# A change to a kernel

A Trainium2 kernel in raw Bass. Each change is traced through the code before it is run; then its result is given, and at the end why.

## The inputs

From the reference program:

~~~python
kernel_name = 'mk_seq_preln_d1_jaxref_r4_92ee07'
_drawn_inputs = setup_inputs
def setup_inputs(seed: int=0):
    np.random.seed(seed)
    _w = jnp.asarray
    def _L0_attn_setup():
        import jax, jax.numpy as jnp
        import numpy as np
        B, L, IN_DIM = (4, 512, 256)
        H, D = (16, 64)
        OUT_DIM = 256
        key = jax.random.key(seed)
        k1, k2, k3 = jax.random.split(key, 3)
        inputs = jax.random.normal(k1, (B, L, IN_DIM), dtype=jnp.float32)
        W_qkv = jax.random.normal(k2, (IN_DIM, 3 * H * D), dtype=jnp.float32) * IN_DIM ** (-0.5)
        W_out = jax.random.normal(k3, (H * D, OUT_DIM), dtype=jnp.float32) * (H * D) ** (-0.5)
        return {'inputs': inputs, 'W_qkv': W_qkv, 'W_out': W_out}
    _L0_attn_in = _L0_attn_setup()
    def _L0_ffn_setup():
        import jax, jax.numpy as jnp
        import numpy as np
        ALPHA = 1.0
        key = jax.random.key(seed)
        ks = jax.random.split(key, 7)
        B, S, IN, OUT = (8, 2048, 256, 256)
        RANK, DDIM, UDIM = (4, 100, 50)
        return {'hidden_states': jax.random.normal(ks[0], (B, S, IN), dtype=jnp.float32), 'W': jax.random.normal(ks[1], (OUT, IN), dtype=jnp.float32) * 0.02, 'b': jax.random.normal(ks[2], (OUT,), dtype=jnp.float32) * 0.02, 'lora_down': jax.random.normal(ks[3], (RANK, DDIM), dtype=jnp.float32) * 0.1, 'lora_up': jax.random.normal(ks[4], (UDIM, RANK), dtype=jnp.float32) * 0.1, 'down_aux': jax.random.normal(ks[5], (DDIM, IN), dtype=jnp.float32) * 0.03, 'up_aux': jax.random.normal(ks[6], (OUT, UDIM), dtype=jnp.float32) * 0.03}
    _L0_ffn_in = _L0_ffn_setup()
    _d = {'L0_attn_inputs': _L0_attn_in['inputs'], 'L0_attn_W_qkv': _L0_attn_in['W_qkv'], 'L0_attn_W_out': _L0_attn_in['W_out'], 'L0_ffn_W': _L0_ffn_in['W'], 'L0_ffn_b': _L0_ffn_in['b'], 'L0_ffn_lora_down': _L0_ffn_in['lora_down'], 'L0_ffn_lora_up': _L0_ffn_in['lora_up'], 'L0_ffn_down_aux': _L0_ffn_in['down_aux'], 'L0_ffn_up_aux': _L0_ffn_in['up_aux']}
    _x0 = _d['L0_attn_inputs']
    _d['L0_attn_inputs'] = jax.random.normal(jax.random.fold_in(jax.random.key(seed), 1), (2, 2048, 256), dtype=_x0.dtype)
    del _x0
    return _d
def setup_inputs(seed=0):
    import zlib
    import numpy as np
    out = dict(_drawn_inputs(seed))
    spreads = {}
    factors = {'L0_ffn_b': 2.939,
     'L0_ffn_lora_down': 3.004,
     'L0_ffn_lora_up': 3.341,
     'L0_ffn_down_aux': 3.105,
     'L0_ffn_up_aux': 3.089}
    for name, (base, spread) in spreads.items():
        noise = np.random.default_rng([zlib.crc32(name.encode()), seed]).standard_normal(out[name].shape)
        drawn = base * np.exp(spread * noise) if base else spread * noise
        out[name] = jnp.asarray(drawn.astype(out[name].dtype))
    for name, factor in factors.items():
        out[name] = (out[name] * factor).astype(out[name].dtype)
    return out
~~~

## The kernel

This version passes the check below. Parts that the changes do not touch are left out, as marked.

~~~python
from contextlib import ExitStack
import concourse.bass as bass
from concourse import mybir
P = 128
F32 = mybir.dt.float32
F32R = mybir.dt.float32r
BF16 = mybir.dt.bfloat16
ALU = mybir.AluOpType
ACT = mybir.ActivationFunctionType
AX = mybir.AxisListType
HEADS = 16
TILE = 512
NB = TILE // P
# ... lines 14 to 16 left out
LOADS = 2
PARTS = 4
# ... lines 19 to 70 left out
def project_qkv(nc, x, w_qkv, q_t, k_t, v, consts, lead, L):
# ... lines 72 to 74 left out
    tiles = tokens // TILE
    QK = 2 * hd // P
# ... lines 77 to 82 left out
    assert GROUPS % BANKS == 0 and HALF % STAGES == 0 and tiles % 2 == 0 and BANKS % 2 == 0
    D = P // 2
    KB = L // P
    PIECE = L // LOADS
    PIECE_TILES = PIECE // TILE
# ... lines 88 to 90 left out
    K_GROUP = QK // 2
    LOADED_AT, CAST_AT, CHUNKS_FROM = 14, 6, 11
    chunk_at, diff_at, after = {}, {}, (0, 0)
    for p in range(LOADS):
        T, g = max((PIECE_TILES * (p + 1), CHUNKS_FROM), after)
        for k in range(CH):
            if chunks[k][0] * P // PIECE == p:
                chunk_at[T, g] = k
                T, g = (T, g + 2) if g + 2 < GROUPS else (T + 1, 1)
        after = (T, g)
    TURN_AT = after
    PLACE_AT = (after[0] + 1, 2)
    assert TURN_AT < (tiles - 1, 0) and PIECE_TILES * LOADS < tiles
    ctx = ExitStack()
    with ctx:
        sb = lambda name, shape, dt=F32: ctx.enter_context(nc.sbuf_tensor("a_" + name, shape, dt))
        sem = lambda name: ctx.enter_context(nc.semaphore("a_" + name))
# ... lines 108 to 125 left out
        raw, shift, part_max = lead["raw"], lead["shift"], lead["part_max"]
        neg_max, max_high, max_low = lead["neg_max"], lead["max_high"], lead["max_low"]
        w_loaded = [sem(f"w_loaded{p}") for p in range(W_PARTS)]
        constants = sem("constants")
        w_hi_ready = sem("w_hi_ready")
        w_lo_ready = sem("w_lo_ready")
        x_loaded = [sem(f"x_loaded{u}") for u in range(2)]
        stats_done = sem("stats_done")
        var_ready = sem("var_ready")
        root_ready = sem("root_ready")
        normalised = sem("normalised")
        transposed = sem("transposed")
        xt_hi_ready = sem("xt_hi_ready")
        xt_lo_ready = sem("xt_lo_ready")
        projected = sem("projected")
        emptied = [sem("emptied_a"), sem("emptied_d")]
        stored = lead["stored"]
        def sink(T, g):
            if g < QK:
                dst, row = (q_t, g) if g < QK // 2 else (k_t, g - QK // 2)
                return dst[row * P:(row + 1) * P, bass.ds(T * TILE, TILE)]
            nb, half = divmod(g - QK, VH)
            return v[bass.ds(T * TILE + nb * P, P), half * TILE:(half + 1) * TILE]
        with nc.Block() as block:
            @block.sync
            def _(sp):
                x_t = x.rearrange("(t n p) c -> t p n c", p=P, n=NB)
                sp.dma_start(x_in[0][:], x_t[0]).then_inc(x_loaded[0], 16)
                w_rows = w_qkv.rearrange("(c p) n -> p c n", p=P)
                for p in range(W_PARTS):
                    sp.dma_start(w_raw[:, :, w_cols(p)], w_rows[:, :, w_cols(p)]).then_inc(w_loaded[p], 16)
                    if p == 1:
                        sp.dma_start(x_in[1][:], x_t[1]).then_inc(x_loaded[1], 16)
                def wait_stored(T, g):
                    sp.wait_ge(stored[g % 2][(g // 2) % STAGES], 16 * (T * (HALF // STAGES) + (g // 2) // STAGES + 1) + 1)
                def load_first_piece(p):
                    for T in range(PIECE_TILES * p, PIECE_TILES * (p + 1)):
                        wait_stored(T, 0)
# ... lines 164 to 169 stand in the diff
                            wait_stored(T, g)
                    src = v[0:L, 0:P].rearrange("(j p) c -> p j c", p=P)
                    sp.dma_start(lead["v_in"][:], src).then_inc(lead["v_loaded"], 16)
                def place_first_max():
                    sp.wait_ge(lead["max_rows_ready"], 1)
                    sp.wait_ge(lead["shift_cleared"], 1)
                    for h in range(2):
                        for i, rows in enumerate((max_high, max_low)):
                            sp.dma_start(shift[h * D + i:h * D + i + 1, :].rearrange("o (b i) -> o b i", i=P),
                                         rows[h * KB:(h + 1) * KB, :]).then_inc(lead["max_placed"], 16)
                def tile(T, u, ahead):
                    for g in range(GROUPS):
                        e, s = g % 2, (g // 2) % STAGES
# ... lines 183 to 188 stand in the diff
                            place_first_max()
                        sp.wait_ge(emptied[e], T * HALF + g // 2 + 1 + BANKS // 2)
                        sp.dma_start(sink(T, g), stage[e][s][:]).then_inc(stored[e][s], 16)
                        if ahead and g == 4:
                            sp.wait_ge(normalised, T + 1)
                            rows = x[bass.ds((T + 2) * TILE, TILE), :].rearrange("(n p) c -> p n c", p=P)
                            sp.dma_start(x_in[u][:], rows).then_inc(x_loaded[u], 16)
                for T in range(tiles):
                    tile(T, T % 2, T + 2 < tiles)
                lead["all_stored"] = 16 * (tiles * HALF // STAGES) + 1
            @block.tensor
            def _(pe):
                pe.sem_inc(projected, 2 * GROUPS)
                def transposes(T, u):
                    pe.wait_ge(normalised, T + 1)
                    for c in range(C):
                        for n in range(NB):
                            last = nc.tensor.transpose(turned[:, c, n * P:(n + 1) * P],
                                                       x_norm[u][:, n, c * P:(c + 1) * P], consts["ident"][:])
                    last.then_inc(transposed, 1)
                def group(T, u, g, first=False):
                    if first and g % NB == 0 and g <= QK:
                        pe.wait_ge(w_lo_ready, g // NB + 1 if g < QK else W_PARTS)
                    pe.wait_ge(emptied[g % 2], T * HALF + g // 2 + 1)
                    out = made[:, g % BANKS, :]
                    k = 0
                    for c in range(C):
                        for a, b in (("hi", "hi"), ("lo", "hi"), ("hi", "lo")):
                            w = (w_hi if a == "hi" else w_lo)
                            xt = (xt_hi if b == "hi" else xt_lo)[u]
                            if g < QK:
                                lhs, rhs = w[:, c, g * P:(g + 1) * P], xt[:, c, :]
                            else:
                                nb, half = divmod(g - QK, VH)
                                lhs = xt[:, c, nb * P:(nb + 1) * P]
                                rhs = w[:, c, 2 * hd + half * TILE:2 * hd + (half + 1) * TILE]
# ... lines 225 to 227 left out
                def chunk_products(k):
# ... lines 229 to 232 left out
                    pe.wait_ge(lead["split_hi"], 2 * (ib * P // PIECE + 1))
# ... lines 234 to 260 left out
                for T in range(tiles):
                    tile(T, T % 2, T + 1 < tiles, T == 0)
            def empty(eng, e, T, g):
                s = (g // 2) % STAGES
                eng.wait_ge(projected, T * GROUPS + g + 1 + 2 * GROUPS)
                eng.wait_ge(stored[e][s], (T * (HALF // STAGES) + (g // 2) // STAGES) * 16 + 1)
# ... lines 267 to 269 left out
            def _(act):
                act.sem_inc(emptied[0], BANKS // 2)
                for s in range(STAGES):
                    act.sem_inc(stored[0][s], 1)
# ... lines 274 to 283 left out
                def split_first(p, which):
                    cols = slice(p * PIECE, (p + 1) * PIECE)
                    act.wait_ge(lead["raw_loaded"][p], 32)
                    nc.scalar.copy((q_hi if which else k_hi)[:, cols], raw[:, p, which, :]).then_inc(lead["split_hi"], 1)
                def tile(T, u, ahead, first=False):
                    for g in range(0, GROUPS, 2):
# ... lines 290 to 292 left out
                        for p in range(LOADS):
                            for which in range(2):
                                if (T, g) == (PIECE_TILES * (p + 1), CAST_AT + 2 * which):
# ... lines 296 to 305 left out
                for T in range(tiles):
                    tile(T, T % 2, T + 1 < tiles, T == 0)
            @block.vector
            def _(dve):
                dve.sem_inc(emptied[1], BANKS // 2)
                for s in range(STAGES):
                    dve.sem_inc(stored[1][s], 1)
# ... lines 313 to 381 left out
                for T in range(tiles):
                    tile(T, T % 2, T + 1 < tiles, T // 2 + 1 if T % 2 == 0 else T // 2 + 2, T == 0)
            @block.gpsimd
            def _(pool):
                make_constants(nc, pool, consts, constants)
                nc.gpsimd.memset(shift[:], 0.0).then_inc(lead["shift_cleared"], 1)
                for p in range(LOADS):
                    for which in range(2):
                        pool.wait_ge(lead["split_hi"], 2 * p + which + 1)
                        for half in range(PIECE_TILES):
                            part = slice(p * PIECE + half * TILE, p * PIECE + (half + 1) * TILE)
                            lo, hi = (q_lo, q_hi) if which else (k_lo, k_hi)
                            nc.gpsimd.tensor_tensor(lo[:, part], raw[:, p, which, half * TILE:(half + 1) * TILE],
                                                    halves(hi[:, part]), ALU.subtract).then_inc(lead["split_lo"], 1)
def plan_chunks(chunks, nb, tiles, first_late):
# ... lines 397 to 404 left out
    for t in range(tiles):
        for s in range(0, nb * (t + 1), 2):
            i, last = s // 2, t == tiles - 1
# ... lines 408 to 421 left out
def attention(nc, q_t, k_t, v, o_t, r_t, w_out, batches, scale, consts, lead, tail):
    hd, tokens = q_t.shape
    L = tokens // batches
    D = hd // HEADS
    assert 2 * D == P and batches == 2
    PAIRS = HEADS // 2
    TI = L // TILE
    KB = L // P
    PIECE = L // LOADS
    units = [(t, j) for t in range(TI) for j in range(NB * (t + 1))]
    U = len(units)
# ... lines 433 to 438 left out
    plan = plan_chunks(chunks, NB, TI, PIECE // P)
    order = [k for at in plan for here in at for k in here]
    turn_of = {k: n for n, k in enumerate(order)}
    LAST_CHUNK_PAIR = max(i for i, at in enumerate(plan) if any(at))
    DIAG = NB * TI
    LAST_ITEM = 2 * PAIRS - 1
    RING = 3
    starts = {NB * t * (t + 1) // 2: t for t in range(TI)}
    def late_tile(n, s, previous):
        t = starts.get(s)
        if t is None or (t == 0 and not previous):
            return []
        return [(n, t - 1)] if t else [(n - 1, TI - 1)]
    def ring_uses(following):
        uses = []
        for s in range(0, U, 2):
            if following:
                uses += [("chunk", k) for here in plan[s // 2] for k in here]
                if s // 2 == LAST_CHUNK_PAIR:
                    uses.append(("turn", 0))
            if s in starts:
                uses.append(("denom", (starts[s] - 1) % TI))
        return uses
    ring_banks, at = {}, 0
    for use in ring_uses(True):
        size = 2 if use[0] == "chunk" else 1
        ring_banks[use] = [(at + i) % RING for i in range(size)]
        at += size
    def ring_order(following):
        last = {}
        for use in ring_uses(True):
            for i, bank in enumerate(ring_banks[use]):
                last[bank] = (use, i, -1)
        before = {}
        for use in ring_uses(following):
            before[use] = [last[bank] for bank in ring_banks[use]]
            for i, bank in enumerate(ring_banks[use]):
                last[bank] = (use, i, 0)
# ... lines 477 to 486 stand in the diff
    freed, pool_done, dve_before, sum_pool_read, sum_ready = {}, {}, {}, {}, {}
    pool_adds = dve_ops = 0
    for n in range(2 * PAIRS):
        for s, (t, j) in enumerate(units):
            if dve_adds(n, s) and j == first_dve(n, t) < NB * t:
                freed[n, s] = ("dve", dve_ops + 1)
            elif dve_adds(n, s):
                dve_before[n, s] = dve_ops
                dve_ops += 1
                freed[n, s] = ("dve", dve_ops)
                full = first_dve(n, t) < NB * t
                if full and j == NB * t + NB - 1:
                    dve_ops += 1
                if t and (j == NB * t + NB - 1 if full else j == NB * t):
                    sum_pool_read[n, t] = dve_ops
                sum_ready[n, t] = dve_ops
            elif j:
                pool_adds += 1
                freed[n, s] = ("pool", pool_adds)
                if j == 1:
                    freed[n, s - 1] = ("pool", pool_adds)
                pool_done[n, t] = pool_adds
    AHEAD = 2
    PR = 8
    LOS = 2 * TI
    assert U % PR == 0 and U % 2 == 0 and LOS == len(LO_SLOTS)
    head = lambda h: slice(h * D, (h + 1) * D)
    late_keys = lambda h, side: consts["late_keys"][head(h), side + 1 - h, :]
    early_queries = lambda h, side: consts["early_queries"][head(h), side + 1 - h, :]
    ctx = ExitStack()
    with ctx:
        sb = lambda name, shape, dt=F32: ctx.enter_context(nc.sbuf_tensor("b_" + name, shape, dt))
        ps = lambda name, shape: ctx.enter_context(nc.psum_tensor("b_" + name, shape, F32))
        sem = lambda name: ctx.enter_context(nc.semaphore("b_" + name))
        tail["dve_ops"] = dve_ops
        split = [lead["split"], sb("split1", [P, 4, L], F32R)]
        k_hi, k_lo, q_hi, q_lo = ([split[u][:, i, :] for u in range(2)] for i in range(4))
        shift = [lead["shift"], sb("shift1", [P, L], BF16)]
        v_in = [lead["v_in"], sb("v_in1", [P, KB, P])]
        raw = [lead["raw"][:, i, :, :] for i in range(LOADS)]
        probs = [sb(f"probs{i}", [P, 2, TILE]) for i in range(PR)]
        sum_pool = sb("sum_pool", [P, 2, TILE])
        o_raw, o_norm, recip, sum_dve = tail["o_raw"], tail["o_norm"], tail["recip"], tail["sum_dve"]
        den_row, den_spread, recip_spread = tail["den_row"], tail["den_spread"], tail["recip_spread"]
        KC = hd // P
# ... lines 532 to 538 stand in the diff
        ring = ps("ring", [P, RING, TILE])
        o_acc = ps("o_acc", [P, TILE])
        raw_loaded = lead["raw_loaded"]
        v_loaded = [lead["v_loaded"], sem("v_loaded1")]
        shift_cleared = lead["shift_cleared"]
        split_hi, split_lo = lead["split_hi"], lead["split_lo"]
        chunk_made, chunk_reduced = lead["chunk_made"], lead["chunk_reduced"]
        neg_max_ready, max_turned, max_rows_ready = lead["neg_max_ready"], lead["max_turned"], lead["max_rows_ready"]
        max_placed = [lead["max_placed"], sem("max_placed1")]
        scores_made = sem("scores_made")
        exp_done = sem("exp_done")
        pv_done = sem("pv_done")
        pool_added = sem("pool_added")
        o_copied, o_ready, o_stored = tail["o_copied"], tail["o_ready"], tail["o_stored"]
        dve_added, denom_made = tail["dve_added"], tail["denom_made"]
        den_copied, den_moved, inverted = tail["den_copied"], tail["den_moved"], tail["inverted"]
        inverse_stored, recip_loaded = tail["inverse_stored"], tail["recip_loaded"]
        wo_loaded = sem("wo_loaded")
        def split_diff(eng, vec, m, u, i):
            part, which = divmod(i, 2)
            p, half = divmod(part, TI // LOADS)
            cols = slice(part * TILE, (part + 1) * TILE)
            inner = slice(half * TILE, (half + 1) * TILE)
            lo, hi = (q_lo, q_hi) if which else (k_lo, k_hi)
            eng.wait_ge(split_hi, m * 2 * LOADS + 2 * p + which + 1)
            vec.tensor_tensor(lo[u][:, cols], raw[p][:, which, inner], halves(hi[u][:, cols]),
                              ALU.subtract).then_inc(split_lo, 1)
        with nc.Block() as block:
            @block.sync
            def _(sp):
                def load_piece(item, p):
                    pair, b = item
                    cols = slice(b * L + p * PIECE, b * L + (p + 1) * PIECE)
                    for i, src in enumerate((k_t, q_t)):
                        sp.dma_start(raw[p][:, i, :], src[bass.ds(pair * P, P), cols]).then_inc(raw_loaded[p], 16)
                def load_v(item):
                    pair, b = item
                    src = v[b * L:(b + 1) * L, bass.ds(pair * P, P)].rearrange("(j p) c -> p j c", p=P)
                    sp.dma_start(v_in[b][:], src).then_inc(v_loaded[b], 16)
                def store_o(n, item, t):
                    pair, b = item
                    wait_apart(sp, o_ready, n * TI + t + 1 + 2, o_stored, 1)
                    cols = slice(b * L + t * TILE, b * L + (t + 1) * TILE)
                    sp.dma_start(o_t[bass.ds(pair * P, P), cols], o_norm[:]).then_inc(o_stored, 16)
                def invert(n, t):
                    wait_apart(sp, den_copied, n * TI + t + 2, o_stored, 1)
# ... lines 585 to 588 left out
                    wait_apart(sp, inverted, n * TI + t + 1, o_stored, 1)
                    sp.dma_start(r_t[t].rearrange("h (p i) -> p h i", i=NB), recip_spread[:]).then_inc(inverse_stored, 16)
                    wait_apart(sp, inverse_stored, (n * TI + t + 1) * 16, o_stored, 1)
# ... lines 592 to 594 left out
                def load_first_o(first, past):
                    sp.wait_ge(split_lo, LOS * (LAST_ITEM + 1))
                    sp.wait_ge(o_stored, 16 * TI * LAST_ITEM + 1)
# ... lines 598 to 602 left out
                    sp.dma_start(tail["o_in"][1][:], o_t[:, TILE:2 * TILE].rearrange("(k p) t -> p k t", p=P)
                                 ).then_inc(tail["o_loaded"][1], 16)
                def place_max(m, u):
                    wait_apart(sp, max_rows_ready, m + 1, shift_cleared, 2)
                    for h in range(2):
                        for i, rows in enumerate((max_high, max_low)):
                            sp.dma_start(shift[u][h * D + i:h * D + i + 1, :].rearrange("o (b i) -> o b i", i=P),
                                         rows[h * KB:(h + 1) * KB, :]).then_inc(max_placed[u], 16)
                def item(pair, u, following, second, previous=True):
                    n = pair * 2 + u
                    nxt = (pair + u, 1 - u)
                    if following:
                        wait_apart(sp, pv_done, n * U + 1 + PR, o_stored, 1)
                        load_v(nxt)
                    if previous:
                        invert(n - 1, TI - 1)
                        store_o(n - 1, (pair - 1 + u, 1 - u), TI - 1)
                    if not following:
                        load_first_o(0, 2)
                    invert(n, 0)
                    store_o(n, (pair, u), 0)
                    for p in range(LOADS):
                        if second:
                            wait_apart(sp, split_lo, (n + 1) * LOS + (p + 1) * (LOS // LOADS), o_stored, 1)
                            load_piece((pair + 1, u), p)
                        if not following:
                            if p == 0:
                                load_first_o(2, PARTS)
                            else:
                                load_second_o()
                        invert(n, p + 1)
                        store_o(n, (pair, u), p + 1)
                    if following:
                        place_max(n + 1, 1 - u)
                sp.sem_inc(o_stored, 1)
# ... lines 638 to 645 stand in the diff
            @block.tensor
            def _(pe):
                def score_unit(n, u, s):
                    t, j = units[s]
                    if s == 0:
                        pe.wait_ge(split_lo, n * LOS + LOS)
                        pe.wait_ge(max_placed[u], (n - u) * 32 + 64)
                    pe.wait_ge(exp_done, n * U + s + 1)
                    off = off_of(t, j)
                    lo = min(off, TILE - 2 * P)
                    queries = slice(t * TILE + lo, (t + 1) * TILE)
                    keys = slice(j * P, (j + 1) * P)
                    diagonal = j >= NB * t
                    for h in range(2):
                        nc.tensor.matmul(scores[s % 2][:, h, lo:TILE], consts["first_rows"][head(h), :],
                                         shift[u][head(h), queries], start=True, stop=False)
                    for term, (a, b) in enumerate(((k_hi, q_hi), (k_hi, q_lo), (k_lo, q_hi))):
                        for h in range(2):
                            last = nc.tensor.matmul(scores[s % 2][:, h, lo:TILE], a[u][head(h), keys],
                                                    b[u][head(h), queries], start=False,
                                                    stop=(term == 2 and not diagonal))
                    if diagonal:
                        for side in range(2):
                            cols = slice(off + side * D, off + (side + 1) * D)
                            for h in range(2):
                                last = nc.tensor.matmul(scores[s % 2][:, h, cols], late_keys(h, side),
                                                        consts["pick"][head(h), :], start=False, stop=(side == 1))
                    last.then_inc(scores_made, 1)
                def ring_free(n, before):
                    for (kind, which), i, back in before:
                        if kind == "chunk":
                            pe.wait_ge(chunk_reduced, (n + 1 + back) * 2 * CH + 2 * turn_of[which] + i + 1)
                        elif kind == "turn":
                            pe.wait_ge(max_rows_ready, n + 2 + back)
                        else:
                            pe.wait_ge(den_copied, (n + back) * TI + which + 2 - (TI if which == TI - 1 else 0))
# ... lines 682 to 697 left out
                def chunk(m, u, k):
                    pe.wait_ge(split_hi, m * 2 * LOADS + 2 * (chunks[k][0] * P // PIECE + 1))
# ... lines 700 to 706 left out
                def pv_unit(n, u, s):
# ... lines 708 to 711 left out
                    if j == 0:
                        pe.wait_ge(o_copied, n * TI + t + 1)
                    pe.wait_ge(exp_done, n * U + s + 1 + 2)
# ... lines 715 to 728 left out
                def item(pair, u, following, previous=True):
                    n = pair * 2 + u
                    for s in range(0, U, 2):
                        places = plan[s // 2] if following else ((), (), ())
                        assert s + AHEAD < U or not any(places)
                        for e in range(2):
                            ahead = s + e + AHEAD
                            if ahead < U:
# ... lines 737 to 739 left out
                            elif following:
                                score_unit(n + 1, 1 - u, ahead - U)
# ... lines 742 to 752 left out
                for n in range(2 * PAIRS):
                    item(n // 2, n % 2, n < LAST_ITEM, n > 0)
            @block.scalar
            def _(act):
                def split_copy(u, p, which, loads):
                    cols = slice(p * PIECE, (p + 1) * PIECE)
                    if which == 0:
                        act.wait_ge(raw_loaded[p], loads)
                        nc.scalar.copy(k_hi[u][:, cols], raw[p][:, 0, :]).then_inc(split_hi, 1)
                    else:
                        nc.scalar.copy(q_hi[u][:, cols], raw[p][:, 1, :]).then_inc(split_hi, 1)
                def exponentials(n, s):
                    t, j = units[s]
                    off = off_of(t, j)
                    act.wait_ge(scores_made, n * U + s + 1)
                    act.wait_ge(pv_done, n * U + s + 1)
                    if (n, s) >= (0, PR):
                        adder, count = freed[(n, s - PR) if s >= PR else (n - 1, s - PR + U)]
                        act.wait_ge(dve_added if adder == "dve" else pool_added, count)
                    nc.scalar.activation(probs[s % PR][:, :, off:], scores[s % 2][:, :, off:], ACT.Exp,
                                         scale=scale).then_inc(exp_done, 1)
                def copy_o(n, t):
                    slot = [s for s, (a, _) in enumerate(units) if a == t][-1]
                    act.wait_ge(pv_done, n * U + slot + 1 + PR)
                    act.wait_ge(o_ready, n * TI + t + 1)
                    nc.scalar.copy(o_raw[t % 2][:], o_acc[:]).then_inc(o_copied, 1)
                def weights_high(i):
                    ks = wo_halves[i]
                    act.wait_ge(wo_loaded, 16)
                    act.wait_ge(scores_made, LAST_ITEM * U)
                    nc.scalar.copy(tail["wo_hi"][:, ks, :], consts["wo_raw"][:, ks, :]).then_inc(tail["w_hi_ready"], 1)
                def first_high(p):
                    act.wait_ge(tail["first_loaded"][p], 16)
                    act.wait_ge(scores_made, LAST_ITEM * U)
                    nc.scalar.copy(tail["o_hi"][:, parts[p], :], tail["o_in"][0][:, parts[p], :]).then_inc(tail["o_hi_ready"], 1)
                def copy_denominators(n, t):
                    act.wait_ge(denom_made, n * TI + t + 1)
                    act.wait_ge(den_moved, (n * TI + t) * 64 + 1)
                    denom = ring[:, ring_banks["denom", t][0], 0:DEN]
                    nc.scalar.copy(den_row[:], denom).then_inc(den_copied, 1)
                def item(pair, u, following, previous=True):
                    n = pair * 2 + u
                    for s, (t, j) in enumerate(units):
                        exponentials(n, s)
                        if s == 0 and following:
                            act.wait_ge(scores_made, n * U + 1)
                        for late in late_tile(n, s - 1, previous):
                            copy_o(*late)
                        for late in late_tile(n, s - 3, previous):
                            copy_denominators(*late)
                        if following:
                            for p in range(LOADS):
                                for which in range(2):
                                    if HI_SLOTS[p][which] == s:
                                        split_copy(1 - u, p, which, (n + 2) * 32)
                        else:
                            if s in WO_SLOTS:
                                weights_high(WO_SLOTS.index(s))
                            if s in PART_SLOTS:
                                first_high(PART_SLOTS.index(s))
                act.sem_inc(exp_done, 2)
                act.sem_inc(o_copied, 1)
                act.sem_inc(den_copied, 1)
                act.sem_inc(den_moved, 1)
                for n in range(2 * PAIRS):
                    item(n // 2, n % 2, n < LAST_ITEM, n > 0)
                copy_o(LAST_ITEM, TI - 1)
            @block.vector
            def _(dve):
                def reduce_chunk(m, k, rowwise, turn):
                    ib, c = chunks[k]
                    width = min(TILE, (ib + 1) * P - c * TILE)
                    dve.wait_ge(chunk_made, m * CH + turn + 1)
                    for h in range(2):
                        nc.vector.tensor_reduce(part_max[:, h, ib, c:c + 1], rowwise[h][:, 0:width], AX.X,
                                                ALU.max).then_inc(chunk_reduced, 1)
                def finish_max(m):
                    dve.wait_ge(chunk_reduced, (m + 1) * 2 * CH)
                    nc.vector.tensor_reduce(neg_max[:, 0:2 * KB].rearrange("p (h b) -> p h b", h=2), part_max[:],
                                            AX.X, ALU.max, negate=True).then_inc(neg_max_ready, 1)
                def take_rows(m):
                    dve.wait_ge(max_turned, m + 1)
# ... lines 835 to 838 left out
                def add_unit(n, s):
# ... lines 840 to 844 left out
                    dve.wait_ge(exp_done, n * U + s + 1 + 2)
# ... lines 846 to 865 left out
                def weights_low(i):
                    ks = wo_halves[i]
                    dve.wait_ge(tail["w_hi_ready"], i + 1)
                    dve.wait_ge(pv_done, LAST_ITEM * U + PR)
# ... lines 870 to 875 left out
                def reciprocals(n, t):
                    dve.wait_ge(den_moved, (n * TI + t + 1) * 64 + 1)
                    nc.vector.reciprocal(recip_spread[:], den_spread[:]).then_inc(inverted, 1)
                def item(pair, u, following, previous=True):
                    n = pair * 2 + u
                    for s, (t, j) in enumerate(units):
# ... lines 882 to 896 left out
                        if not following and s - 1 in PART_SLOTS:
                            first_low(PART_SLOTS.index(s - 1))
                for n in range(2 * PAIRS):
                    item(n // 2, n % 2, n < LAST_ITEM, n > 0)
            @block.gpsimd
            def _(pool):
                def normalise(n, t):
                    pool.wait_ge(recip_loaded, (n * TI + t + 1) * 32)
                    pool.wait_ge(o_copied, n * TI + t + 2)
                    pool.wait_ge(o_stored, (n * TI + t) * 16 + 1)
                    nc.gpsimd.tensor_tensor(o_norm[:], o_raw[t % 2][:], recip[:], ALU.mult).then_inc(o_ready, 1)
                def item(pair, u, following, previous=True):
                    n = pair * 2 + u
                    for s, (t, j) in enumerate(units):
                        if j and not dve_adds(n, s):
                            pool.wait_ge(exp_done, n * U + s + 1 + 2)
# ... lines 913 to 926 left out
                for n in range(2 * PAIRS):
                    item(n // 2, n % 2, n < LAST_ITEM, n > 0)
def project_and_ffn(nc, x, o_t, r_t, bias, ffn_weights, out, consts, tail):
# ... lines 930 to 936 left out
    tiles = tokens // TILE
    ctx = ExitStack()
    with ctx:
        sb = lambda name, shape, dt=F32: ctx.enter_context(nc.sbuf_tensor("c_" + name, shape, dt))
        sem = lambda name: ctx.enter_context(nc.semaphore("c_" + name))
# ... lines 942 to 993 left out
        stored = [sem(f"stored{u}") for u in range(2)]
        halfway = tiles // 2
        first_loaded = tail["first_loaded"]
        all_pairs = HEADS // 2
        o_tiles = tiles * all_pairs
        last_t = tiles // 2 - 1
        last_denom = y[1][:, 0, 0:DEN]
        with nc.Block() as block:
            @block.sync
            def _(sp):
# ... lines 1004 to 1009 left out
                def store(T, u):
                    wait_apart(sp, out_ready, T + 1 + 2, first_loaded[0], 16)
                    sp.dma_start(out[bass.ds(T * TILE, TILE), :].rearrange("(n p) c -> p n c", p=P), out_sb[u][:]
                                 ).then_inc(stored[u], 16)
                def step(T, u, ahead_o, ahead_x, store_last):
                    if ahead_o:
                        wait_apart(sp, o_lo_ready, T + 1 + PARTS, first_loaded[0], 16)
# ... lines 1017 to 1022 left out
                for u in range(2):
                    sp.sem_inc(stored[u], 1)
# ... lines 1025 to 1041 left out
                wait_apart(sp, o_lo_ready, PARTS, first_loaded[0], 16)
                for dst, src in ((down[:], down_t[:, :]), (aux[:], down_aux[:, :]), (up[:], up_t[:, :]),
                                 (up_aux[:], up_aux_t[:, :]), (w_in[:], w_t.rearrange("(c p) n -> p c n", p=P))):
                    sp.dma_start(dst, src).then_inc(merge_loaded, 16)
# ... lines 1046 to 1053 left out
                for T in range(1, tiles - 3):
                    step(T, T % 2, True, True, True)
                step(tiles - 3, 1, False, True, True)
                step(tiles - 2, 0, False, False, True)
                store(tiles - 2, 0)
                store(tiles - 1, 1)
                for u in range(2):
                    sp.wait_ge(stored[u], 16 * halfway + 1)
            @block.tensor
            def _(pe):
                def out_project(T, u, blocks):
                    if blocks[0] == 0:
                        pe.wait_ge(o_lo_ready, T + PARTS)
                        pe.wait_ge(x1_ready, T + 1)
                    for n in blocks:
                        k = 0
                        for kc in range(KC):
                            for a, b in ((o_hi, wo_hi), (o_lo, wo_hi), (o_hi, wo_lo)):
                                last = nc.tensor.matmul(y[u][:, n, :], a[u][:, kc, n * P:(n + 1) * P], b[:, kc, :],
                                                        start=(k == 0), stop=(k == 3 * KC - 1))
                                k += 1
                    if blocks[-1] == NB - 1:
                        last.then_inc(y_made, 1)
                def transposes(T, u):
                    pe.wait_ge(normalised, T + 1)
                    for c in range(C):
                        for n in range(NB):
                            last = nc.tensor.transpose(turned[:, c, n * P:(n + 1) * P],
                                                       x_norm[u][:, n, c * P:(c + 1) * P], consts["ident"][:])
                    last.then_inc(transposed, 1)
                def feed_forward(T, u):
                    pe.wait_ge(merged, 1)
                    pe.wait_ge(xt_ready, T + 1)
                    pe.wait_ge(out_ready, T + 2)
                    for n in range(NB):
                        for c in range(C):
                            last = nc.tensor.matmul(ffn[:, n, :], xt[u][:, c, n * P:(n + 1) * P],
                                                    w_ffn_t[:, c, :], start=(c == 0), stop=(c == C - 1))
# ... lines 1092 to 1099 stand in the diff
                pe.wait_ge(tail["dve_added"], tail["dve_ops"])
                for c in range(4):
                    h, half = divmod(c, 2)
                    cols = slice(half * DEN, (half + 1) * DEN)
                    last = nc.tensor.matmul(last_denom[c * P // 4:(c + 1) * P // 4, :], consts["ones"][:, 0:P // 4],
                                            tail["sum_dve"][last_t % 2][:, h, cols], start=True, stop=True)
                last.then_inc(tail["denom_made"], 1)
                pe.wait_ge(merge_loaded, 16 * 5)
                nc.tensor.matmul(d_ps, down[:], aux[:], start=True, stop=True).then_inc(d_made, 1)
                pe.wait_ge(d_copied, 1)
                nc.tensor.matmul(t_ps, up[:], d_sb[:], start=True, stop=True).then_inc(t_made, 1)
                pe.wait_ge(t_copied, 1)
                for c in range(C):
                    last = nc.tensor.matmul(l_ps[:, c, :], t_sb[:, c * P:(c + 1) * P], up_aux[:], start=True, stop=True)
                last.then_inc(l_made, 1)
                pe.wait_ge(tail["den_copied"], o_tiles + 1)
                for T in range(1, tiles):
                    step(T, T % 2)
                transposes(tiles - 1, 1)
                feed_forward(tiles - 1, 1)
            @block.scalar
            def _(act):
                def high(T, u, loads):
                    act.wait_ge(o_loaded[u], (loads - (u == 0)) * 16)
                    act.wait_ge(y_made, T + 1)
                    nc.scalar.copy(o_hi[u][:], o_in[u][:]).then_inc(o_hi_ready, 1)
                def take_root(T, u):
                    act.wait_ge(var_ready, T + 1)
                    nc.scalar.activation(root[u][:], var_eps[u][:], ACT.Sqrt).then_inc(root_ready, 1)
                def turn(T, u):
                    act.wait_ge(transposed, T + 1)
                    nc.scalar.copy(xt[u][:], turned[:]).then_inc(xt_ready, 1)
                act.sem_inc(y_made, 2)
                high(1, 1, 1)
                act.wait_ge(tail["denom_made"], o_tiles)
# ... lines 1135 to 1144 left out
                turn(tiles - 2, 0)
                take_root(tiles - 1, 1)
                turn(tiles - 1, 1)
            @block.vector
            def _(dve):
                LINKS = 2 + ROOT_LINKS
                def low(T, u):
                    dve.wait_ge(o_hi_ready, T + PARTS)
# ... lines 1153 to 1176 left out
                def finish(T, u, uses):
                    dve.wait_ge(ffn_made, T + 1)
                    dve.wait_ge(biased, T + 1 + 2)
                    dve.wait_ge(stored[u], uses * 16 + 1)
# ... lines 1181 to 1201 left out
                norm(tiles - 1, 1, halfway)
                finish(tiles - 2, 0, halfway - 1)
                finish(tiles - 1, 1, halfway - 1)
# ... lines 1205 to 1221 left out
def attend(nc, rows, w_qkv, w_out, bias, ffn_weights, out_rows, drams, batches, length, scale, consts):
    q_t, k_t, v, o_t, r_t = drams
    with ExitStack() as ctx:
        sb = lambda name, shape, dt=F32: ctx.enter_context(nc.sbuf_tensor("f_" + name, shape, dt))
        sem = lambda name: ctx.enter_context(nc.semaphore("f_" + name))
        lead = {
# ... lines 1228 to 1230 left out
            "raw": sb("raw", [P, LOADS, 2, length // LOADS]),
# ... lines 1232 to 1235 left out
            "raw_loaded": [sem(f"raw_loaded{i}") for i in range(LOADS)],
            "v_loaded": sem("v_loaded"),
            "stored": [[sem(f"stored_{e}{i}") for i in range(STAGES)] for e in "ad"],
            "max_placed": sem("max_placed"),
        }
        for name in ("prepared", "shift_cleared", "split_hi", "split_lo", "chunk_made", "chunk_reduced", "neg_max_ready",
                     "max_turned", "max_high_ready", "max_rows_ready"):
            lead[name] = sem(name)
        project_qkv(nc, rows, w_qkv, q_t, k_t, v, consts, lead, length)
        with ExitStack() as later:
            sb = lambda name, shape, dt=F32: later.enter_context(nc.sbuf_tensor("g_" + name, shape, dt))
            sem = lambda name: later.enter_context(nc.semaphore("g_" + name))
            hd, cin = w_out.shape
            KC = hd // P
            tail = {
# ... lines 1251 to 1257 left out
                "o_in": [lead["raw"][:].rearrange("p a b (c t) -> p (a b c) t", t=TILE), sb("o_in1", [P, KC, TILE])],
# ... lines 1259 to 1263 left out
                "first_loaded": [sem(f"first_loaded{p}") for p in range(PARTS)],
# ... lines 1265 to 1269 left out
            attention(nc, q_t, k_t, v, o_t, r_t, w_out, batches, scale, consts, lead, tail)
            project_and_ffn(nc, rows, o_t, r_t, bias, ffn_weights, out_rows, consts, tail)
def build(nc, x, w_qkv, w_out, w_t, bias, down_t, up_t, down_aux, up_aux_t, out):
# ... lines 1273 to 1277 left out
    q_t = nc.dram_tensor("q_t", [hd, tokens], F32).ap()
    k_t = nc.dram_tensor("k_t", [hd, tokens], F32).ap()
    v = nc.dram_tensor("v", [tokens, hd], F32).ap()
    o_t = nc.dram_tensor("o_t", [hd, tokens], F32).ap()
    r_t = nc.dram_tensor("r_t", [length // TILE, 2, TILE], F32).ap()
    with ExitStack() as ctx:
# ... lines 1284 to 1293 left out
        attend(nc, rows, w_qkv, w_out, bias, (w_t, down_t, up_t, down_aux, up_aux_t), out_rows,
               (q_t, k_t, v, o_t, r_t), batches, length, float(hd // HEADS) ** -0.5, consts)
# ... lines 1296 to 1322 left out
~~~

## The check

Each version is built for the chip and then run in the instruction-level simulator with its race detector on. The run must end, and the outputs must be finite and agree with the reference within bounds. A version can fail by a data race, a semaphore race, a deadlock, NaN or inf, wrong values, a read of memory that it has not written, or a refusal by the build. The simulator fills memory that was never written with NaN and refuses most reads of bytes that still belong to an earlier tile.

## Change 1, to the kernel above

~~~diff
--- before.py
+++ after.py
@@ -164,6 +164,14 @@
                         wait_stored(T, K_GROUP)
                     for i, src in enumerate((k_t, q_t)):
                         sp.dma_start(raw[:, p, i, :], src[0:P, p * PIECE:(p + 1) * PIECE]).then_inc(lead["raw_loaded"][p], 16)
+                def load_second_piece(p):
+                    for T in range(PIECE_TILES * p, PIECE_TILES * (p + 1)):
+                        wait_stored(L // TILE + T, 0)
+                        wait_stored(L // TILE + T, K_GROUP)
+                    sp.wait_ge(lead["split_lo"], 2 * PIECE_TILES * (p + 1))
+                    for i, src in enumerate((k_t, q_t)):
+                        sp.dma_start(raw[:, p, i, :], src[0:P, L + p * PIECE:L + (p + 1) * PIECE]
+                                     ).then_inc(lead["raw_loaded"][p], 16)
                 def load_first_v():
                     for T in range(L // TILE):
                         for g in range(QK, GROUPS, VH):
@@ -183,6 +191,8 @@
                         for p in range(LOADS):
                             if (T, g) == (PIECE_TILES * (p + 1) - 1, LOADED_AT):
                                 load_first_piece(p)
+                            if (T, g) == (tiles - LOADS + p, LOADED_AT):
+                                load_second_piece(p)
                         if (T, g) == (L // TILE, 2):
                             load_first_v()
                         if (T, g) == PLACE_AT:
@@ -477,10 +487,10 @@
         return before, last
     ring_before = {following: ring_order(following)[0] for following in (True, False)}
     ring_last = ring_order(False)[1]
-    LATE_FULL = 4
+    LATE_FULL = (0, 1, 2, 6)
     def dve_adds(n, s):
         t, j = units[s]
-        return j >= NB * t - (LATE_FULL if n == LAST_ITEM and t == TI - 1 else 1 if t else 0)
+        return j >= NB * t - (LATE_FULL[t] if n == LAST_ITEM else 1 if t else 0)
     def first_dve(n, t):
         return next(j for j in range(NB * (t + 1)) if dve_adds(n, starts_of[t] + j))
     starts_of = {t: s for s, t in starts.items()}
@@ -532,7 +542,7 @@
         parts = [slice(p * KC // PARTS, (p + 1) * KC // PARTS) for p in range(PARTS)]
         wo_halves = [slice(0, KC // 2), slice(KC // 2, KC)]
         WO_SLOTS = (4, 5)
-        PART_SLOTS = [U - 16 + 3 * p for p in range(PARTS)]
+        PART_SLOTS = [12 + 3 * p for p in range(PARTS)]
         part_max, neg_max = lead["part_max"], lead["neg_max"]
         max_high, max_low = lead["max_high"], lead["max_low"]
         scores = [ps(f"scores{i}", [P, 2, TILE]) for i in range(2)]
@@ -638,8 +648,6 @@
                 for of_engine in lead["stored"]:
                     for of_stage in of_engine:
                         sp.wait_ge(of_stage, lead["all_stored"])
-                for p in range(LOADS):
-                    load_piece((0, 1), p)
                 sp.dma_start(consts["wo_raw"][:], w_out.rearrange("(k p) n -> p k n", p=P)).then_inc(wo_loaded, 16)
                 for n in range(2 * PAIRS):
                     item(n // 2, n % 2, n < LAST_ITEM, n + 1 < LAST_ITEM, n > 0)
@@ -1092,8 +1100,11 @@
                     last.then_inc(ffn_made, 1)
                 def step(T, u):
                     out_project(T, u, [0, 1])
-                    transposes(T - 1, 1 - u)
+                    if T < tiles - 1:
+                        transposes(T - 1, 1 - u)
                     out_project(T, u, [2, 3])
+                    if T == tiles - 1:
+                        transposes(T - 1, 1 - u)
                     feed_forward(T - 1, 1 - u)
                 pe.wait_ge(w_lo_ready, 2)
                 out_project(0, 0, [0, 1, 2, 3])
~~~

### Trace

1. Hunks in order.
   - H1 adds `load_second_piece(p)`: `raw[:, p]`, `q_t`/`k_t` columns from L, waits on `stored` and `split_lo`, increments `raw_loaded[p]`.
   - H2 calls it at `(tiles - LOADS + p, LOADED_AT)`.
   - H3 makes `LATE_FULL` a tuple, moving adds between Pool and DVE in the last item.
   - H4 moves `PART_SLOTS`, where ACT runs `first_high` and DVE runs `first_low`.
   - H5 removes the `load_piece((0, 1), p)` loop.
   - H6 moves the last step's `transposes(T - 1, ...)` behind `out_project(T, u, [2, 3])`.

2. Sizes. L = 2048, tokens 4096, tiles 8, hd 1024, QK 16, VH 2, GROUPS 24, HALF 12, PIECE 1024, PIECE_TILES 2, K_GROUP 8, TI 4, U = 4+8+12+16 = 40. Starts are {0:0, 4:1, 12:2, 24:3}. LAST_ITEM = 15.

3. H1/H2, DRAM source. The calls fall at (6,14) and (7,14).
   - p=0 reads columns 2048..3071, which are token tiles 4 and 5, and waits for groups 0 and 8 of those tiles. `sink` puts group 0 in q_t rows 0..127 and group 8 in k_t rows 0..127, exactly `src[0:P]`.
   - p=1 reads tiles 6 and 7. At (7,14) SP has already issued (7,0) and (7,8), so it does not wait for a store still behind it on its queue.
   - Could another store on the same stage fill the count early? A later store on a stage follows `emptied`, and `empty` first waits for the previous count of `stored[e][s]`. Stores of one stage are therefore serial, and the full count means landed data, as the Trainium skill's DMA page requires of a completion semaphore.

4. H1, overwriting `raw[:, p]`. Its printed readers are `split_first` on ACT and the subtraction on Pool.
   - Pool makes 2 × 2 = 4 `split_lo` increments per p, so `2 * PIECE_TILES * (p + 1)` is 4, then 8: all reads of that piece.
   - Pool waits `split_hi >= 2*p + which + 1` before each, so both ACT copies are complete too. Each `split_hi` increment sits on the copy itself.
   - DVE's body in this block is left out, but LOS = 8 equals Pool's total, so no other engine makes a counted split.

5. H1, could SP block for ever on `split_lo`? ACT casts p=0 at (2,6) and (2,8), and p=1 at (4,6) and (4,8). SP at (6,14) already needed ACT's evacuation of tile 6, well past these. Pool needs only `split_hi`, so the wait ends.

6. H1 with `raw_loaded`. The first load gives 32, the second 64. ACT's `wait_ge(..., 32)` for both `which` is ordered before the second load through `split_hi` and `split_lo`, so the new increments cannot satisfy it.

7. H5. The removed loop made the same loads with the same increments. The waits on `lead["stored"]` stay. The next consumer is `split_copy(1 - u, p, which, (n + 2) * 32)`: at n=0 it waits for 64, which is what step 6 leaves. At n=1 it needs 96, from `load_piece((1, 0), p)` in item 0, unchanged.

8. H3 by hand for n=15. t=0: 0 and t=1: 1, both as before. t=2: DVE from j=6 (was 7). t=3: DVE from j=6 (was 8).
   - t=2: j=6 records `("dve", dve_ops + 1)`; j=7 is the next op and combines both; j=8..11 add four and the final merge one, total 6 instead of 5.
   - t=3: j=6 with 7, then 8..15, then the merge. Pool keeps j=1..5 in both.
   - Two adjacent full units opening the DVE sum is the shape that the last t=3 already had with 4.
   - Could the eight probs slots jam? Unit 18 (t=2, j=6) is freed by the op of unit 19; exp of unit 26 waits for it. Unit 30 is freed at 31, before exp 38. Both precede the waiter.
   - `freed`, `sum_pool_read`, `sum_ready` and `tail["dve_ops"]` come from the same functions. `add_unit`'s full body is left out.

9. H4. Slots change from 24,27,30,33 to 12,15,18,21. ACT now waits for `first_loaded[0]` after exp 12. Can this cycle?
   - SP issues parts 0 and 1 after `store_o` of (14,3). ACT copied that output at s=1 and its denominators at s=3. DVE inverts and Pool normalises in left-out slots.
   - `copy_o(15, 1)` at s=13 waits `o_ready >= 62`; with the offset of 2 shown by `store_o`, that means 60 normalisations, including (14,3). The old code thus already needed Pool to reach it without exp 14. A cycle would follow if Pool placed it right behind its add of unit 13, which no printed line shows.
   - Parts 2 and 3 follow `store_o(15, 0)`. ACT's inputs for it leave at s=5 and s=7, against the wait at s=18. The same bound from start 4 gives at most slot 17, so that one closes.

10. H4, memory. `first_high` reads `o_in[0]`, an alias of raw. `load_first_o` still waits `split_lo >= 128` (LOS × 16), hence all uses of raw are over. The write to `o_hi` is guarded by `scores_made >= LAST_ITEM * U`, a count independent of the slot; `weights_high` uses it at slots 4 and 5. `first_low`'s body is left out. Counts on `o_hi_ready` stay in order p=0..3.

11. H6. For T=7, `out_project` blocks [2,3] now precede the wait for `normalised >= 7`. Does writing y[1] blocks 2,3 lose its guard against T=5's readers? PE passed `transposes(5)` in step(6), after `normalised >= 6`, and blocks 0,1 of y[1] were already written at this same point.
    - `turned` is rewritten by transposes(6) after `feed_forward(5)`, which waited `xt_ready >= 6`; that holds.
    - Blocks [2,3] have no wait, so `y_made` comes sooner and no cycle arises. `feed_forward(6)` still follows its transposes.

12. Weighing. No fault follows from the printed lines. The riskiest new access is the early overwrite of `raw[:, p]` during projection, closed by `sp.wait_ge(lead["split_lo"], 2 * PIECE_TILES * (p + 1))`. The residual doubt is a hang from the earlier `first_high(0)`, depending on an unseen slot for the normalisation. The forecast is that the version passes.

Verdict before the run: it passes the check (chance of passing: 82 in 100).

### Result

The version failed with a data race.

~~~text
RaceCondition: Single-core race (core 0)
WRITE(b_probs4) without proper synchronization with prior op READ(a_stage_a0) that updates f_stored_a0 to 513, but this WRITE only waited on f_stored_a0 >= 497. The prior op is SDMA packets on HWDGE queue of SP (qSPDynamicHW) engines 0,1,2,3,4,5,6,7,8,9,10,11,12,13,14,15 (#213 on engine 0).
Prior Instruction I-494 :  SP DMACopy wait:S[a_emptied_a]>=96 out=[dt.float32@v_set+3801088:[[1024, 128], [1, 512]]] in=[dt.float32@a_stage_a0_set:[[512, 128], [1, 512]]] queue=qSPDynamicHW mode=Copy oob_is_err=True cce_op=AluOpType.bypass single_packet=False ant_dge_precooked=True  update:S[f_stored_a0]+=16
Current Instruction I-17765 : ACT Activation wait:S[b_pv_done]>=5 out=[dt.float32@b_probs4_set:[[1024, 128], [1, 1024]]] in=[dt.float32@b_scores0_set:[[1024, 128], [1, 1024]], 0, 0.125, 0] func=ActivationFunctionType.Exp  update:S[b_exp_done]++1
~~~

## Trying a fix

ACT's `Exp` for (0, 4) writes `b_probs4` over bytes that the last `a_stage_a0` store may still be reading. That store is `sink(7, 18)`, v row 3712. Its completion makes `stored[0][0]` 16 × 32 + 1 = 513. ACT's last evacuation of the stage waited only for (7 × 4 + 3) × 16 + 1 = 497. SP still waits for 513, but the removal of `load_piece((0, 1), p)` behind that wait cut its path to ACT. `raw_loaded` reaching 64 formerly meant that all stores had ended, likely in time through an early `HI_SLOTS` entry; now the projection supplies 64 earlier. ACT needs its own full-count waits on all six stages before its first exponential. `exp_done` and `split_hi` then carry that order to the later adders and splitters; `wo_loaded` comes too late.

~~~diff
--- before.py
+++ after.py
@@ -823,4 +823,7 @@
                 act.sem_inc(den_copied, 1)
                 act.sem_inc(den_moved, 1)
+                for of_engine in lead["stored"]:
+                    for of_stage in of_engine:
+                        act.wait_ge(of_stage, lead["all_stored"])
                 for n in range(2 * PAIRS):
                     item(n // 2, n % 2, n < LAST_ITEM, n > 0)
~~~

The `Exp` now follows the full count of 513 on `f_stored_a0`, so the store has finished reading. SP issued all those stores in the preceding block, and they depend on nothing in attention, so the new waits should end. No count or allocation changes, and the early loads stay. A later fault could still surface in the altered last item, through left-out parts of `add_unit` or `first_low`; that is the main remaining doubt. Chance of passing: 84 in 100.

The patched version passed the check.

The run confirms that ACT's own waits end the race and that no count hangs; the patched version was not run on a chip. It cures the fault and keeps every hunk of the change. It gives up overlap of units 0 to 3 with the last stores. "ACT needs" the waits "before its first exponential" is too strong: the message concerns unit 4, so before (0, 4) would do for that pair. The message names only `a_stage_a0`, and the lines that allocate the stages are left out, so the text does not show whether the waits on the other five stages are needed. The values of `HI_SLOTS` are left out too, so the slot at which the old order reached ACT is inferred.

## Why change 1 failed

When the old buffer's last DMA read is on SP's HWDGE queue, a compute engine may write the reused SBUF only after a wait, its own or one passed on to it, that covers that read. The rule comes from the code and the message. Before the change, SP's loads behind the full-count waits protected these lines.

A chip is exposed too: an issued DMA has not necessarily finished its SBUF read, and a late one would store probabilities into `v`. How likely that is on a chip: not run.

The trace in hindsight. Step 7 stopped short at "The waits on `lead["stored"]` stay." That is true, but they stay on SP's queue only. The step checked that the `raw_loaded` counts were unchanged, and took a load with the same increment to carry the same ordering.

Step 12 is false where it says "No fault follows from the printed lines": the printed code showed the danger. `project_qkv` allocates in its own `ExitStack`, which closes before `attention` allocates `probs`; `empty` waits only for the previous use of a stage; and neither `exponentials` nor `split_copy` waits on `stored`.

Step 9 is also unsupported where it says "at most slot 17". A bound for the previous item's last tile need not carry over to tile 0, since the slots of the normalisation are left out. The printed `copy_o(15, 2)`, at s=25, gives the needed bound of 63 only there. The patched version keeps those slots and ran to the end, so no hang arose there in the simulator.

To carry over. When a load is moved ahead of completion waits, list what other engines learned through that load's semaphore, including the release of SBUF that a later scope reuses. An unchanged count can stand for a weaker ordering.
